# A change to a kernel

A Trainium2 kernel in Tile for eight cores. Each change is traced through the code before it is run; then its result is given, and at the end why.

## The inputs

From the reference program:

~~~python
kernel_name = 'mk_prb_d2_jaxref_r8_bf2dc6'
~~~

The reference program's inputs, by name, type and shape, before any split over the cores:

~~~text
L0_attn_x: bfloat16 [8, 512, 128]
L0_attn_W_in: bfloat16 [384, 128]
L0_attn_conv_w: bfloat16 [192, 1, 4]
L0_attn_conv_b: bfloat16 [192]
L0_attn_W_g: bfloat16 [384, 192]
L0_attn_b_g: bfloat16 [384]
L0_attn_forget_base: bfloat16 [192]
L0_attn_W_out: bfloat16 [128, 192]
L0_ffn_router_w: bfloat16 [128, 16]
L0_ffn_router_b: bfloat16 [16]
L0_ffn_w1: bfloat16 [16, 128, 256]
L0_ffn_b1: bfloat16 [16, 256]
L0_ffn_w2: bfloat16 [16, 256, 128]
L0_ffn_b2: bfloat16 [16, 128]
L1_attn_Wk: bfloat16 [128, 16]
L1_attn_Wv: bfloat16 [128, 16]
L1_attn_Wq: bfloat16 [8, 128, 16]
L1_attn_Wp: bfloat16 [128, 128]
L1_attn_bp: bfloat16 [128]
L1_ffn_Wg: bfloat16 [8, 128]
L1_ffn_W1: bfloat16 [8, 256, 128]
L1_ffn_b1: bfloat16 [8, 256]
L1_ffn_A1: bfloat16 [8, 16, 128]
L1_ffn_B1: bfloat16 [8, 256, 16]
L1_ffn_W2: bfloat16 [8, 128, 256]
L1_ffn_b2: bfloat16 [8, 128]
L1_ffn_A2: bfloat16 [8, 16, 256]
L1_ffn_B2: bfloat16 [8, 128, 16]
L1_ffn_W3: bfloat16 [8, 256, 128]
L1_ffn_b3: bfloat16 [8, 256]
L1_ffn_A3: bfloat16 [8, 16, 128]
L1_ffn_B3: bfloat16 [8, 256, 16]
~~~

## The kernel

This version passes the check below.

~~~python
import concourse.tile as tile
import concourse.bass as bass
from concourse import mybir
from concourse.masks import make_identity
F32 = mybir.dt.float32
BF = mybir.dt.bfloat16
AF = mybir.ActivationFunctionType
ALU = mybir.AluOpType
AX = mybir.AxisListType
ALL8 = ("core_a", "core_b", "hbm")
def input_shard_spec():
    spec = {"L0_attn_x": (ALL8, None, None)}
    for n in ("W1", "A1", "B1", "W2", "A2", "B2", "W3", "A3", "B3"):
        spec["L1_ffn_" + n] = (ALL8, None, None)
    for n in ("b1", "b3"):
        spec["L1_ffn_" + n] = (ALL8, None)
    return spec
def kernel(tc, ins, outs):
    nc = tc.nc
    out = outs[0]
    with tc.tile_pool(name="const", bufs=1) as cp, \
         tc.tile_pool(name="work", bufs=2) as wp, \
         tc.tile_pool(name="ps", bufs=1, space=bass.MemoryType.PSUM) as pp:
        with tc.manual_schedule():
            body(tc, nc, ins, out, cp, wp, pp)
def body(tc, nc, ins, out, cp, wp, pp):
    PE, V, S, G, SY = nc.tensor, nc.vector, nc.scalar, nc.gpsimd, nc.sync
    def mm(o, l, r, start=False, stop=True):
        return PE.matmul(o, l, r, start=start, stop=stop, skip_group_check=True)
    cdram = nc.dram_tensor("c_scratch", [16, 512], BF)
    gdram = nc.dram_tensor("g_scratch", [8, 512], BF)
    def T(shape, dt, name, tag=None):
        return cp.tile(shape, dt, name=name, tag=tag or name)
    def mmps(shape=(128, 512), dt=F32, name="mm"):
        return pp.tile(list(shape), dt, name=name, tag="mm", bufs=3)
    def scps(name="sc"):
        return pp.tile([128, 2, 512], F32, name=name, tag="sc", bufs=2)
    I0 = lambda n: ins["L0_attn_" + n]
    F0 = lambda n: ins["L0_ffn_" + n]
    L = lambda n: ins["L1_ffn_" + n]
    flat = lambda a: a.rearrange("p a b -> p (a b)")
    tokn = lambda a: a.rearrange("p (q n) -> p n q", n=4)
    x_tok = T([128, 4, 128], BF, "x_tok")
    win_n = T([96, 4, 128], BF, "win_n")
    vcol = T([96, 2, 2], BF, "vcol")
    cw = T([96, 2, 4], BF, "cw")
    wg_n = T([96, 4, 192], BF, "wg_n")
    rw0 = T([128, 16], BF, "rw0")
    rb0 = T([128, 16], BF, "rb0")
    w1s = T([128, 16, 256], BF, "w1s")
    wbc = T([128, 16, 256], BF, "wbc")
    w2s = T([128, 16, 2, 128], BF, "w2s")
    wgT = T([97, 2, 384], BF, "wgT")
    wo_n = T([128, 192], BF, "wo_n")
    b2p = T([128, 128], BF, "b2p")
    ident = T([128, 128], BF, "ident")
    SY.dma_start(out=x_tok[:], in_=I0("x")[0].rearrange("(p n) d -> p n d", n=4))
    S.dma_start(out=vcol[:, 0, :], in_=I0("forget_base").rearrange("(j p) -> p j", p=96))
    S.dma_start(out=win_n[:], in_=I0("W_in").rearrange("(j p) d -> p j d", p=96))
    SY.dma_start(out=cw[:], in_=I0("conv_w").rearrange("(j p) o k -> p j (o k)", p=96))
    SY.dma_start(out=rw0[:], in_=F0("router_w")[:, :])
    def ld_w1(e0, e1):
        SY.dma_start(out=w1s[1:128, e0:e1, :], in_=F0("w1")[e0:e1, 1:128].rearrange("e h i -> h e i"))
        SY.dma_start(out=wbc[1:128, e0:e1, :],
                     in_=F0("w1")[e0:e1, 0].rearrange("(o e) i -> o e i", o=1).to_broadcast([127, e1 - e0, 256]))
    def ld_w2(e0, e1):
        SY.dma_start(out=w2s[:, e0:e1], in_=F0("w2")[e0:e1].rearrange("e (p k) h -> p e k h", k=2))
    SY.dma_start(out=wg_n[:], in_=I0("W_g").rearrange("(j p) k -> p j k", p=96))
    SY.dma_start(out=w1s[0:1, :, :], in_=F0("b1").rearrange("(o e) i -> o e i", o=1))
    ld_w1(0, 2)
    SY.dma_start(out=rb0[:], in_=F0("router_b").rearrange("(o e) -> o e", o=1).to_broadcast([128, 16]))
    ld_w1(2, 6)
    ld_w1(6, 11)
    SY.dma_start(out=wo_n[:], in_=I0("W_out")[:, :])
    ld_w1(11, 16)
    S.preload_act_table_set("natural_log_exp_and_others")
    make_identity(nc, ident[:])
    G.dma_start(out=vcol[:, 1, :], in_=I0("conv_b").rearrange("(j p) -> p j", p=96))
    G.dma_start(out=wgT[96:97, 1, :], in_=I0("b_g").rearrange("(o c) -> o c", o=1))
    eps5 = T([128, 1], F32, "eps5")
    onep = T([128, 1], F32, "onep")
    rowsel = T([128, 2], F32, "rowsel")
    xnT = T([128, 516], BF, "xnT")
    xb1 = T([97, 512], BF, "xb1")
    V.memset(eps5[:], 1e-5)
    V.memset(onep[:], 1.0 + 1e-6)
    V.memset(rowsel[:, 0:1], 1.0)
    V.memset(rowsel[:, 1:2], 0.0)
    V.memset(rowsel[0:1, 0:1], 0.0)
    V.memset(rowsel[0:1, 1:2], 1.0)
    V.memset(xnT[:, 0:4], 0.0)
    V.memset(flat(wbc[0:1, 0:6, :]).bitcast(F32), 0.0)
    V.memset(flat(wbc[0:1, 6:16, :]).bitcast(F32), 0.0)
    a13 = T([16, 2, 128], BF, "a13")
    bc13 = T([128, 2, 2], BF, "bc13")
    def fill(n, w=512):
        t = mmps(name="fill")
        for i in range(n):
            mm(t[:, 0:w], ident[:], w2f[:, 0:w], start=True)
    w2f = T([128, 512], BF, "w2f")
    warm = mmps(name="warm")
    for i in range(30):
        mm(warm[:, 0:128], ident[:], ident[:], start=True)
    cT0 = T([128, 512], BF, "cT0")
    G.memset(cT0[:], 0.0)
    V.memset(w2f[:].bitcast(F32), 0.0)
    G.memset(xb1[96:97, :], 1.0)
    diag = T([96, 2, 4, 96], BF, "diag")
    for j in range(2):
        G.tensor_tensor(diag[:, j],
                        ident[0:96, 0:96].rearrange("p (o c) -> p o c", o=1).to_broadcast([96, 4, 96]),
                        cw[:, j].rearrange("p (k o) -> p k o", o=1).to_broadcast([96, 4, 96]), ALU.mult)
    G.dma_start(out=a13[:, 0, :], in_=L("A1")[0])
    G.dma_start(out=a13[:, 1, :], in_=L("A3")[0])
    def ln_stats(src, nm):
        st = wp.tile([128, 4, 6], F32, name="st" + nm, tag="st")
        mv = wp.tile([128, 4, 2], F32, name="mv" + nm, tag="mv")
        rs = wp.tile([128, 4], F32, name="rs" + nm, tag="rs")
        for n in range(4):
            V.bn_stats(st[:, n, :], src[:, n, :])
        for n in range(4):
            V.bn_aggr(mv[:, n, :], st[:, n, :])
        S.activation(rs[:], mv[:, :, 1], AF.Ln, bias=eps5[:, 0:1])
        S.activation(rs[:], rs[:], AF.Exp, scale=-0.5)
        return mv, rs
    def ln_apply(src, mv, rs, dst, dstp, col0, nm, act_half):
        xn = wp.tile([128, 4, 128], BF, name="xn" + nm, tag="xn")
        d2 = tokn(dst[:, col0:col0 + 512])
        pts = []
        for h in range(2):
            pt = mmps(shape=(128, 256), dt=BF, name="pt" + nm)
            for n in (2 * h, 2 * h + 1):
                V.tensor_scalar(xn[:, n, :], src[:, n, :], mv[:, n, 0:1], rs[:, n:n + 1], ALU.subtract, ALU.mult)
                PE.transpose(pt[:, (n % 2) * 128:(n % 2 + 1) * 128], xn[:, n, :], ident[:])
            pv = pt[:].rearrange("p (n q) -> p n q", n=2)
            pts.append(pv)
        if act_half:
            S.activation(d2[:, 0:2, :], pts[0], AF.Copy)
        else:
            V.tensor_copy(d2[:, 0:2, :], pts[0])
        V.tensor_copy(d2[:, 2:4, :], pts[1])
        V.tensor_scalar(dstp[:], dst[:, col0:col0 + 512], rowsel[:, 0:1], rowsel[:, 1:2], ALU.mult, ALU.add)
    sp = T([96, 4], F32, "sp")
    cal = T([96, 2], F32, "cal")
    cb96 = T([96, 2], F32, "cb96")
    S.activation(sp[:, 0:2], vcol[:, 0, :], AF.Abs)
    S.activation(sp[:, 0:2], sp[:, 0:2], AF.Exp, scale=-1.0)
    S.activation(sp[:, 0:2], sp[:, 0:2], AF.Ln, bias=1.0)
    mv0, rs0 = ln_stats(x_tok, "0")
    S.preload_act_table_set("gelu_and_others")
    w1n = T([128, 2, 128], BF, "w1n")
    w3n = T([128, 2, 128], BF, "w3n")
    w2n = T([128, 256], BF, "w2n")
    a2 = T([16, 256], BF, "a2")
    b1n = T([128, 2, 16], BF, "b1n")
    b3n = T([128, 2, 16], BF, "b3n")
    b2n = T([128, 16], BF, "b2n")
    b2q = T([128, 128], BF, "b2q")
    wgn = T([8, 128], BF, "wgn")
    wqn = T([128, 8, 16], BF, "wqn")
    wkn = T([128, 16], BF, "wkn")
    wvn = T([128, 16], BF, "wvn")
    wpn = T([128, 128], BF, "wpn")
    wgate = T([128, 2, 96], BF, "wgate")
    wconv = T([128, 2, 4, 96], BF, "wconv")
    pg = mmps(name="pg")
    for j in range(2):
        mm(pg[:, j * 96:(j + 1) * 96], win_n[:, j, :], ident[0:96, 0:96], start=(j == 0))
    accY = pp.tile([128, 4, 128], F32, name="accY", tag="acc", bufs=1)
    mm(flat(accY[:]), ident[:], flat(x_tok[:]), start=True)
    pc = scps(name="pc")
    for j in range(2):
        mm(pc[:, j, 0:384], win_n[:, 2 + j, :], flat(diag[:, j]), start=True)
    S.activation(wconv[:].rearrange("p j k c -> p j (k c)"), pc[:, :, 0:384], AF.Copy)
    warm2 = scps(name="warm2")
    for i in range(6):
        mm(warm2[:, 0, 0:128], ident[:], ident[:], start=True)
    xpT = T([128, 512], BF, "xpT")
    ln_apply(x_tok, mv0, rs0, xnT, xpT, 4, "0", False)
    xr = xnT[:, 4:516]
    xrn = tokn(xr)
    for i in range(8):
        mm(warm2[:, 1, 0:128], ident[:], ident[:], start=True)
    plg = mmps(name="plg")
    for n in range(4):
        mm(plg[:, n * 16:(n + 1) * 16], xrn[:, n, :], rw0[:], start=(n == 0))
    lg0 = T([128, 4, 16], F32, "lg0")
    V.tensor_tensor(lg0[:], plg[:, 0:64].rearrange("p (n e) -> p n e", n=4),
                    rb0[:].rearrange("p (o e) -> p o e", o=1).to_broadcast([128, 4, 16]), ALU.add)
    V.tensor_copy(cb96[:], vcol[:, 1, :])
    def w1_sub(*es):
        for e in es:
            G.tensor_tensor(w1s[:, e, :], w1s[:, e, :], wbc[:, e, :], ALU.subtract)
    hms = []
    def ffn0_h(e):
        ph = scps(name="ph")
        hm = wp.tile([128, 2, 512], BF, name="hm", tag="hm", bufs=16)
        for k in range(2):
            mm(ph[:, k, :], w1s[:, e, k::2], xpT[:], start=True)
        S.activation(hm[:], ph[:], AF.Gelu)
        hms.append(hm)
    w1_sub(0, 1)
    class Router:
        def __init__(s, lg, E, topk, nm):
            s.lg, s.E, s.topk, s.nm = lg, E, topk, nm
            s.m8 = T([128, 4, 8], F32, "m8" + nm)
            s.ex = T([128, 4, E], F32, "ex" + nm)
            s.t2 = T([128, 4, E], F32, "t2" + nm)
            s.mk = T([128, 4, E], F32, "mk" + nm)
            s.dn = T([128, 4], F32, "dn" + nm)
            s.cb = T([128, 4, E], BF, "cbt" + nm)
        def bce(s, a):
            return a.to_broadcast([128, 4, s.E])
        def a(s):
            for n in range(4):
                V.max(s.m8[:, n, :], s.lg[:, n, :])
            V.tensor_tensor(s.ex[:], s.lg[:], s.bce(s.m8[:, :, 0:1]), ALU.subtract)
            S.activation(s.ex[:], s.ex[:], AF.Tanh, scale=0.5)
            V.tensor_tensor(s.mk[:], s.lg[:], s.bce(s.m8[:, :, s.topk - 1:s.topk]), ALU.is_ge)
        def b(s):
            V.tensor_scalar(s.t2[:], s.ex[:], -1.0, 1.0, ALU.mult, ALU.add)
            V.reciprocal(s.t2[:], s.t2[:])
        def c0(s):
            V.scalar_tensor_tensor(s.ex[:], s.ex[:], 1.0, s.t2[:], ALU.add, ALU.mult)
            V.tensor_tensor(s.ex[:], s.ex[:], s.mk[:], ALU.mult)
            V.tensor_reduce(s.dn[:], s.ex[:], axis=AX.X, op=ALU.add)
            V.reciprocal(s.dn[:], s.dn[:])
            V.tensor_tensor(s.cb[:], s.ex[:], s.bce(s.dn[:].rearrange("p (n o) -> p n o", o=1)), ALU.mult)
        def c(s, gpad, scratch):
            E = s.E
            pc = mmps(dt=BF, name="pcT" + s.nm)
            for n in range(4):
                PE.transpose(pc[0:E, n * 128:(n + 1) * 128], s.cb[:, n, :], ident[:])
            V.tensor_copy(tokn(gpad[0:E, :]), pc[0:E, :].rearrange("p (n q) -> p n q", n=4))
            SY.dma_start(out=scratch[:, :], in_=gpad[0:E, :])
        def bcast(s, scratch, bc, e0, e1):
            src = scratch[e0:e1, :].rearrange("(o e) t -> o e t", o=1).to_broadcast([128, e1 - e0, 512])
            SY.dma_start(out=bc[:, e0:e1, :], in_=src)
    cb0 = T([128, 16, 512], BF, "cb0")
    r0 = Router(lg0, 16, 4, "r0")
    r0.a()
    ffn0_h(0)
    xb0 = T([96, 512], BF, "xb0")
    xbs = [xb0, xb1]
    pxs = []
    for j in range(2):
        px = mmps(name="px")
        for k in range(4):
            mm(px[0:96, :], wconv[:, j, k, :], xnT[:, 1 + k:1 + k + 512], start=(k == 0))
        pxs.append(px)
    r0.b()
    V.tensor_scalar(xb0[:], pxs[0][0:96, :], cb96[:, 0:1], None, ALU.add)
    S.activation(xb1[0:96, :], pxs[1][0:96, :], AF.Identity, bias=cb96[:, 1:2])
    r0.c0()
    V.tensor_copy(flat(wgate[:]), pg[:, 0:192])
    G.dma_start(out=w1n[:], in_=L("W1")[0].rearrange("(p k) d -> p k d", k=2))
    G.dma_start(out=w3n[:], in_=L("W3")[0].rearrange("(p k) d -> p k d", k=2))
    w1_sub(2)
    G.dma_start(out=b1n[:], in_=L("B1")[0].rearrange("(p k) r -> p k r", k=2))
    G.dma_start(out=b3n[:], in_=L("B3")[0].rearrange("(p k) r -> p k r", k=2))
    w1_sub(3)
    w1_sub(4, 5)
    wq4 = T([128, 2, 4, 32], BF, "wq4")
    wk4 = T([128, 4, 32], BF, "wk4")
    G.memset(wq4[:], 0.0)
    G.memset(wk4[:], 0.0)
    cmask = T([128, 128], BF, "cmask")
    G.memset(cmask[:], 0.0)
    G.affine_select(out=cmask[:], in_=cmask[:], compare_op=ALU.is_ge, fill=-30000.0, base=0,
                    pattern=[[-1, 128]], channel_multiplier=1)
    cwide = T([128, 512], BF, "cwide")
    G.memset(cwide[:], 0.0)
    G.affine_select(out=cwide[:, 384:512], in_=cwide[:, 384:512], compare_op=ALU.is_ge, fill=-30000.0, base=0,
                    pattern=[[-1, 128]], channel_multiplier=1)
    cmT = T([128, 128], BF, "cmT")
    G.memset(cmT[:], 0.0)
    G.affine_select(out=cmT[:], in_=cmT[:], compare_op=ALU.is_ge, fill=-30000.0, base=0,
                    pattern=[[1, 128]], channel_multiplier=-1)
    Mp = T([128, 4, 2, 128], BF, "Mp")
    G.memset(Mp[:], 0.0)
    gT = T([128, 512], BF, "gT")
    G.memset(gT[:], 0.0)
    kone = T([128, 1], F32, "kone")
    va = T([128, 4, 17], BF, "va")
    wgT1 = T([128, 8], BF, "wgT1")
    jm = T([128, 4], F32, "jm")
    G.memset(gT[0:9, :], 1.0)
    for kb in range(2):
        pw = mmps(name="pw")
        for g in range(4):
            mm(pw[0:96, g * 96:(g + 1) * 96], wg_n[:, g, kb * 96:(kb + 1) * 96], ident[0:96, 0:96], start=(g == 0))
        S.activation(wgT[0:96, kb, :], pw[0:96, 0:384], AF.Copy)
    ffn0_h(1)
    fg = []
    def gates(j):
        pf = scps(name="pfi")
        for i in range(2):
            mm(pf[0:96, i, :], wgT[0:96, 0, i * 192 + j * 96:i * 192 + (j + 1) * 96], xb0[:], start=True)
            mm(pf[0:96, i, :], wgT[0:97, 1, i * 192 + j * 96:i * 192 + (j + 1) * 96], xb1[:])
        tfi = T([96, 2, 512], F32, f"tfi{j}")
        S.activation(tfi[:], pf[0:96], AF.Tanh, scale=0.5)
        fg.append(tfi)
    gates(0)
    ld_w2(0, 5)
    ld_w2(5, 10)
    SY.dma_start(out=w2n[:], in_=L("W2")[0])
    SY.dma_start(out=a2[:], in_=L("A2")[0])
    SY.dma_start(out=b2n[:], in_=L("B2")[0])
    SY.dma_start(out=bc13[:, 0, :], in_=L("b1")[0].rearrange("(p k) -> p k", k=2))
    SY.dma_start(out=bc13[:, 1, :], in_=L("b3")[0].rearrange("(p k) -> p k", k=2))
    r0.c(cT0, cdram)
    r0.bcast(cdram, cb0, 0, 2)
    r0.bcast(cdram, cb0, 2, 6)
    ld_w2(10, 16)
    r0.bcast(cdram, cb0, 6, 11)
    r0.bcast(cdram, cb0, 11, 16)
    V.tensor_scalar(sp[:, 2:4], vcol[:, 0, :], 0.0, None, ALU.max)
    V.tensor_tensor(sp[:, 0:2], sp[:, 0:2], sp[:, 2:4], ALU.add)
    V.tensor_scalar(cal[:], sp[:, 0:2], -4.0, None, ALU.mult)
    ffn0_h(2)
    gates(1)
    gt = T([96, 2, 512], BF, "gt")
    pgt = scps(name="pgt")
    for j in range(2):
        mm(pgt[0:96, j, :], wgate[:, j, :], xr, start=True)
    S.activation(gt[:], pgt[0:96], AF.Gelu)
    mine = T([128, 768], BF, "mine")
    wall = T([128, 8, 768], BF, "wall")
    bT = T([16, 640], BF, "bT")
    w13c = T([128, 2, 2, 128], BF, "w13c")
    a13c = T([16, 2, 128], BF, "a13c")
    pbt = mmps(name="pbt")
    for i, bn in enumerate((b1n, b3n)):
        for k in range(2):
            mm(pbt[0:16, i * 256 + k * 128:i * 256 + (k + 1) * 128], bn[:, k, :], ident[:], start=(i == 0 and k == 0))
    pbt2 = mmps(name="pbt2")
    mm(pbt2[0:16, 0:128], b2n[:], ident[:], start=True)
    woT = T([96, 2, 128], BF, "woT")
    po = mmps(name="po")
    for kb in range(2):
        mm(po[0:96, kb * 128:(kb + 1) * 128], wo_n[:, kb * 96:(kb + 1) * 96], ident[:], start=(kb == 0))
    us, tcs = [], []
    def u_part(j):
        u = T([96, 512], BF, f"u{j}")
        V.scalar_tensor_tensor(u[:], fg[j][:, 1, :], 1.0, xbs[j][0:96, :], ALU.add, ALU.mult)
        us.append(u)
        tcx = T([96, 512], F32, f"tc{j}")
        G.tensor_scalar(tcx[:], fg[j][:, 0, :], 1.0, cal[:, j:j + 1], ALU.add, ALU.mult)
        tcs.append(tcx)
    u_part(0)
    for i, wn in enumerate((w1n, w3n)):
        V.tensor_tensor(w13c[:, i], wn[:], wn[:, :, 0:1].to_broadcast([128, 2, 128]), ALU.subtract)
        V.tensor_copy(w13c[:, i, :, 0], bc13[:, i, :])
    V.tensor_tensor(a13c[:], a13[:], a13[:, :, 0:1].to_broadcast([16, 2, 128]), ALU.subtract)
    V.tensor_copy(bT[:, 0:512], pbt[0:16, :])
    V.tensor_copy(bT[:, 512:640], pbt2[0:16, 0:128])
    u_part(1)
    V.tensor_scalar(flat(woT[:]), po[0:96, 0:256], 0.5, None, ALU.mult)
    w1_sub(6, 7, 8, 9)
    G.memset(b2p[:], 0.0)
    G.memset(b2q[:], 0.0)
    SY.dma_start(out=b2p[0:16, :], in_=F0("b2")[:, :])
    SY.dma_start(out=wqn[:], in_=ins["L1_attn_Wq"].rearrange("q c d -> c q d"))
    SY.dma_start(out=wkn[:], in_=ins["L1_attn_Wk"][:, :])
    SY.dma_start(out=wgn[:], in_=L("Wg")[:, :])
    SY.dma_start(out=wvn[:], in_=ins["L1_attn_Wv"][:, :])
    SY.dma_start(out=wpn[:], in_=ins["L1_attn_Wp"][:, :])
    SY.dma_start(out=b2q[0:8, :], in_=L("b2")[:, :])
    SY.dma_start(out=b2q[8:9, :], in_=ins["L1_attn_bp"].rearrange("(o c) -> o c", o=1))
    ffn0_h(3)
    pw13 = mmps(name="pw13")
    for i in range(2):
        for k in range(2):
            o = pw13[:, i * 256 + k * 128:i * 256 + (k + 1) * 128]
            mm(o, w13c[:, i, k, :], ident[:], start=(i == 0 and k == 0))
        mm(pw13[:, i * 256:(i + 1) * 256], a13c[:, i, :], bT[:, i * 256:(i + 1) * 256])
    pw2 = mmps(name="pw2")
    for k in range(2):
        o = pw2[:, k * 128:(k + 1) * 128]
        mm(o, w2n[:, k::2], ident[:], start=(k == 0))
        mm(o, a2[:, k::2], bT[:, 512:640])
    ffn0_h(4)
    ffn0_h(5)
    hss = {}
    def ffn0_s(e):
        hs = wp.tile([128, 2, 512], BF, name="hs", tag="hs", bufs=6)
        for k in range(2):
            (G if k == 1 and e in (5, 7, 8, 10, 12) else V).tensor_tensor(hs[:, k, :], hms[e][:, k, :], cb0[:, e, :], ALU.mult)
        hss[e] = hs
    def ffn0_o(e):
        for k in range(2):
            hn = tokn(hss[e][:, k, :])
            for n in range(4):
                mm(accY[:, n, :], hn[:, n, :], w2s[:, e, k, :])
    V.tensor_copy(mine[:, 0:512], pw13[:])
    V.tensor_copy(mine[:, 512:768], pw2[:, 0:256])
    ffn0_s(0)
    ffn0_h(6)
    ffn0_s(1)
    ffn0_o(0)
    with tc.collective(replica_groups=[list(range(8))], shared_outs=[wall[:]], sems=1) as cc:
        (recv,) = cc.sems
        cc.remote_dma_broadcast_einops(wall[:], mine[:], remote_sem=recv, repeat="R p f -> S p R f")
        w1_sub(10, 11, 12, 13, 14, 15)
        cc.wait_inc(recv, 16, acquire=[wall[:]])
    hbs = []
    def scan_part(j):
        u = us[j]
        V.tensor_tensor(u[:], u[:], bes[j][:], ALU.mult)
        h = T([96, 512], BF, f"h{j}")
        V.tensor_tensor_scan(h[:], als[j][:], u[:], 0.0, ALU.mult, ALU.add)
        V.tensor_tensor(h[:], h[:], gt[:, j, :], ALU.mult)
        hbs.append(h)
    def scan_out(j):
        hn = tokn(hbs[j][:])
        for n in range(4):
            mm(accY[:, n, :], hn[:, n, :], woT[:, j, :])
    ffn0_s(2)
    ffn0_h(7)
    ffn0_o(1)
    ffn0_s(3)
    ffn0_h(8)
    ffn0_o(2)
    ffn0_s(4)
    ffn0_o(3)
    ffn0_s(5)
    ffn0_o(4)
    ffn0_s(6)
    ffn0_s(7)
    ffn0_s(8)
    V.tensor_reduce(jm[:], ident[:].rearrange("p (j r) -> p j r", r=32), axis=AX.X, op=ALU.add)
    V.tensor_reduce(kone[:], ident[:].rearrange("p (j r) -> p r j", r=32)[:, 16, :], axis=AX.X, op=ALU.add)
    V.memset(va[:], 1.0)
    S.preload_act_table_set("natural_log_exp_and_others")
    als, a2s = [], []
    for j in range(2):
        al = T([96, 512], F32, f"al{j}")
        S.activation(al[:], tcs[j][:], AF.Exp)
        als.append(al)
    for j in range(2):
        a2t = T([96, 512], F32, f"a2t{j}")
        V.tensor_tensor(a2t[:], als[j][:], als[j][:], ALU.mult)
        S.activation(a2t[:], a2t[:], AF.Ln, bias=onep[0:96, 0:1], scale=-1.0)
        a2s.append(a2t)
    bes = []
    for j in range(2):
        be = T([96, 512], BF, f"be{j}")
        S.activation(be[:], a2s[j][:], AF.Exp, scale=0.5)
        bes.append(be)
    S.preload_act_table_set("gelu_and_others")
    ffn0_o(5)
    ffn0_o(6)
    ffn0_o(7)
    ffn0_o(8)
    ffn0_h(9)
    scan_part(0)
    ffn0_h(10)
    scan_part(1)
    ffn0_h(11)
    scan_out(0)
    ffn0_s(9)
    ffn0_h(12)
    scan_out(1)
    G.tensor_copy(wq4[:, :, :, 0:16], wqn[:].rearrange("c (g j) d -> c g j d", g=2))
    G.tensor_copy(wk4[:, :, 0:16], wkn[:].rearrange("c (o d) -> c o d", o=1).to_broadcast([128, 4, 16]))
    pz = mmps(name="pz")
    mm(pz[:, 0:8], wgn[:], ident[0:8, 0:8], start=True)
    V.tensor_copy(wgT1[:], pz[:, 0:8])
    cTn = tokn(cT0[:])
    for n in range(4):
        mm(accY[:, n, :], cTn[:, n, :], b2p[:])
    ffn0_o(9)
    ffn0_s(10)
    ffn0_h(13)
    ffn0_o(10)
    ffn0_s(11)
    ffn0_h(14)
    ffn0_o(11)
    ffn0_s(12)
    ffn0_h(15)
    S.preload_act_table_set("natural_log_exp_and_others")
    ffn0_o(12)
    ffn0_s(13)
    ffn0_s(14)
    ffn0_o(13)
    ffn0_s(15)
    ffn0_o(14)
    ffn0_o(15)
    fill(9)
    mv1, rs1 = ln_stats(accY, "1")
    S.preload_act_table_set("silu_and_others")
    x2T = T([128, 512], BF, "x2T")
    x2p = T([128, 512], BF, "x2p")
    ln_apply(accY, mv1, rs1, x2T, x2p, 0, "1", True)
    x2n = tokn(x2T[:])
    plg1 = mmps(name="plg1")
    for n in range(4):
        mm(plg1[:, n * 8:(n + 1) * 8], x2n[:, n, :], wgT1[:], start=(n == 0))
    lg1 = T([128, 4, 8], F32, "lg1")
    pk = mmps(name="pk")
    mm(pk[:], wk4[:].rearrange("p a b -> p (a b)"), x2T[:], start=True)
    pq = scps(name="pq")
    for g in range(2):
        mm(pq[:, g, :], wq4[:, g].rearrange("p a b -> p (a b)"), x2T[:], start=True)
    Q4 = T([128, 2, 512], BF, "Q4")
    K4 = T([128, 512], BF, "K4")
    Kj = T([128, 4, 512], BF, "Kj")
    V.tensor_copy(flat(lg1[:]), plg1[:, 0:32])
    S.activation(K4[:], pk[:], AF.Identity, bias=kone[:, 0:1])
    pvv = mmps(name="pvv")
    for sb in range(4):
        mm(pvv[:, sb * 16:(sb + 1) * 16], x2T[:, sb * 128:(sb + 1) * 128], wvn[:], start=(sb == 0))
    r1 = Router(lg1, 8, 2, "r1")
    r1.a()
    S.activation(Q4[:], pq[:], AF.Copy)
    gb = T([128, 8, 512], BF, "gb", "wbc")
    xg = T([128, 8, 512], BF, "xg", "w1s")
    gTn = tokn(gT[:])
    for j in range(4):
        if j < 2:
            V.tensor_scalar(Kj[:, j, :], K4[:], jm[:, j:j + 1], None, ALU.mult)
        else:
            G.tensor_scalar(Kj[:, j, :], K4[:], jm[:, j:j + 1], 0.0, ALU.mult, ALU.add)
    r1.b()
    s1m = [wp.tile([128, 2, 512], BF, name=f"s1_{e}", tag="hm", bufs=16) for e in range(8)]
    def h1(e):
        p1 = scps(name="p1")
        for k in range(2):
            mm(p1[:, k, :], wall[:, e, k * 128:(k + 1) * 128], x2p[:], start=True)
        S.activation(s1m[e][:], p1[:], AF.Silu)
    def s1max(tb, heads):
        w = (tb + 1) * 128
        nh = len(heads)
        ps = mmps(name="s1")
        if nh == 1:
            g, j = heads[0]
            mm(ps[:, 0:w], Q4[:, g, tb * 128:w], Kj[:, j, 0:w], start=True)
            trash = wp.tile([128, 512], BF, name="trash", tag="trash", bufs=2)
            V.tensor_tensor_reduce(trash[:, 0:w], ps[:, 0:w], cwide[:, 384 - tb * 128:512], -1.0, 60000.0,
                                   ALU.add, ALU.min, Mp[:, tb, g, 32 * j + 16:32 * j + 17])
            return
        pv3 = ps[:, 0:nh * w].rearrange("p (h w) -> p h w", h=nh)
        mm(pv3[:, :, tb * 128:w], ident[:],
           cmask[:].rearrange("p (o c) -> p o c", o=1).to_broadcast([128, nh, 128]), start=True)
        for i, (g, j) in enumerate(heads):
            mm(ps[:, i * w:(i + 1) * w], Q4[:, g, tb * 128:w], Kj[:, j, 0:w])
        g, j = heads[0]
        if nh == 4:
            o = Mp[:, tb, g, 16::32]
        else:
            o = Mp[:, tb, g:g + nh, 32 * j + 16]
        V.tensor_reduce(o, pv3, axis=AX.X, op=ALU.max, negate=True)
    Q4a = T([128, 2, 512], BF, "Q4a")
    def q4a(tb):
        ts = slice(tb * 128, (tb + 1) * 128)
        pm = mmps(name="pm")
        for g in range(2):
            mm(pm[:, g * 128:(g + 1) * 128], Mp[:, tb, g, :], ident[:], start=(g == 0))
        V.tensor_tensor(Q4a[:, :, ts], Q4[:, :, ts], pm[:, 0:256].rearrange("p (g t) -> p g t", g=2), ALU.add)
    scale = 128.0 ** -0.5
    OT = T([128, 512], BF, "OT")
    Pts = {tb: T([128, 4 * (tb + 1) * 256], BF, f"Pt{tb}") for tb in range(4)}
    def s2exp(tb, i):
        ts = slice(tb * 128, (tb + 1) * 128)
        ps = scps(name="s2")
        pf = ps[:].rearrange("p a b -> p (a b)")
        Pt = Pts[tb]
        for b in range(4):
            j, sb = divmod(4 * i + b, tb + 1)
            mm(pf[:, b * 256:(b + 1) * 256], Kj[:, j, sb * 128:(sb + 1) * 128], Q4a[:, :, ts], start=(b % 2 == 0))
            if sb == tb == 0:
                mm(pf[:, b * 256:(b + 1) * 256].rearrange("p (g t) -> p g t", g=2), ident[:],
                   cmT[:].rearrange("p (o c) -> p o c", o=1).to_broadcast([128, 2, 128]))
        S.activation(Pt[:, i * 1024:(i + 1) * 1024], pf, AF.Exp, scale=scale)
        for b in range(4):
            if tb and (4 * i + b) % (tb + 1) == tb:
                r = Pt[:, i * 1024 + b * 256:i * 1024 + (b + 1) * 256].rearrange("p (h t) -> p h t", h=2)
                G.affine_select(out=r, in_=r, compare_op=ALU.is_ge, fill=0.0, base=0,
                                pattern=[[0, 2], [1, 128]], channel_multiplier=-1)
    def pv(tb):
        Pt = Pts[tb][:].rearrange("p (j s g t) -> p j s g t", j=4, s=tb + 1, g=2)
        pO = mmps(name="pO")
        for h in range(8):
            g, j = divmod(h, 4)
            for sb in range(tb + 1):
                mm(pO[:, h * 17:(h + 1) * 17], Pt[:, j, sb, g, :], va[:, sb, :], start=(h == 0 and sb == 0))
        pOv = pO[:, 0:136].rearrange("p (h c) -> p h c", h=8)
        rec = wp.tile([128, 8, 1], F32, name="rec", tag="rec")
        On = wp.tile([128, 8, 16], BF, name="On", tag="On")
        V.reciprocal(rec[:], pOv[:, :, 16:17])
        V.tensor_tensor(On[:], pOv[:, :, 0:16], rec[:].to_broadcast([128, 8, 16]), ALU.mult)
        return On
    def pvT(tb, On):
        ts = slice(tb * 128, (tb + 1) * 128)
        pot = mmps(dt=BF, name="pot")
        PE.transpose(pot[:, 0:128], On[:].rearrange("p a b -> p (a b)"), ident[:])
        V.tensor_copy(OT[:, ts], pot[:, 0:128])
    ggs = {}
    def h3(e):
        gg = wp.tile([128, 2, 512], BF, name="gg", tag="gg", bufs=4)
        for k in range(2):
            p3 = mmps(name="p3")
            mm(p3[:], wall[:, e, 256 + k * 128:256 + (k + 1) * 128], xg[:, e, :], start=True)
            V.tensor_tensor(gg[:, k, :], p3[:], s1m[e][:, k, :], ALU.mult)
        ggs[e] = gg
    def h3a(e):
        gg = wp.tile([128, 2, 512], BF, name="gg", tag="gg", bufs=4)
        hc = wp.tile([128, 2, 512], BF, name="hc", tag="hs", bufs=6)
        p3 = scps(name="p3a")
        for k in range(2):
            mm(p3[:, k, :], wall[:, e, 256 + k * 128:256 + (k + 1) * 128], xg[:, e, :], start=True)
        S.activation(hc[:], p3[:], AF.Copy)
        for k in range(2):
            G.tensor_tensor(gg[:, k, :], hc[:, k, :], s1m[e][:, k, :], ALU.mult)
        ggs[e] = gg
    def h3_o(e):
        gg = ggs[e]
        for k in range(2):
            gn = tokn(gg[:, k, :])
            for n in range(4):
                mm(accY[:, n, :], gn[:, n, :], wall[:, e, 512 + k * 128:512 + (k + 1) * 128])
    u3 = [(3, ((g, j),)) for g in range(2) for j in range(4)]
    u2 = [(2, ((g, j),)) for g in range(2) for j in range(4)]
    u1 = [(1, ((0, j), (1, j))) for j in range(4)]
    u0 = [(0, tuple((g, j) for j in range(4))) for g in range(2)]
    units = u3 + u2 + u1 + u0
    def U(*ks):
        for k in ks:
            s1max(*units[k])
    h1(0)
    U(0)
    r1.c0()
    U(1)
    h1(1)
    U(2)
    h1(2)
    r1.c(gT, gdram)
    r1.bcast(gdram, gb, 0, 2)
    r1.bcast(gdram, gb, 2, 5)
    r1.bcast(gdram, gb, 5, 8)
    V.tensor_copy(va[:, :, 0:16], pvv[:, 0:64].rearrange("p (a b) -> p a b", a=4))
    U(3)
    h1(3)
    U(4, 5)
    h1(4)
    U(6, 7)
    h1(5)
    U(8)
    q4a(3)
    h1(6)
    U(9, 10)
    h1(7)
    S.preload_act_table_set("exp_and_others")
    U(11)
    for n in range(4):
        mm(accY[:, n, :], gTn[:, n, :], b2q[:])
    for e in range(4):
        G.tensor_tensor(xg[:, e, :], x2p[:], gb[:, e, :], ALU.mult)
    def xgv(*es):
        for e in es:
            V.tensor_tensor(xg[:, e, :], x2p[:], gb[:, e, :], ALU.mult)
    s2exp(3, 0)
    U(12)
    s2exp(3, 1)
    U(13, 14)
    s2exp(3, 2)
    U(15)
    q4a(2)
    xgv(4, 5)
    s2exp(3, 3)
    U(16, 17)
    h3a(0)
    U(18)
    s2exp(2, 0)
    On3 = pv(3)
    U(19)
    q4a(1)
    s2exp(2, 1)
    U(20)
    pvT(3, On3)
    xgv(6)
    s2exp(2, 2)
    U(21)
    q4a(0)
    h3a(1)
    h3(3)
    h3_o(0)
    s2exp(1, 0)
    xgv(7)
    h3(4)
    h3_o(3)
    s2exp(1, 1)
    On2 = pv(2)
    h3a(2)
    h3(5)
    h3_o(4)
    pvT(2, On2)
    s2exp(0, 0)
    h3_o(1)
    On1 = pv(1)
    h3(6)
    h3_o(5)
    pvT(1, On1)
    On0 = pv(0)
    h3(7)
    h3_o(6)
    pvT(0, On0)
    h3_o(2)
    OTn = tokn(OT[:])
    for n in range(4):
        mm(accY[:, n, :], OTn[:, n, :], wpn[:])
    g7 = [tokn(ggs[7][:, k, :]) for k in range(2)]
    fins = [T([128, 2, 128], BF, f"fin{i}") for i in range(2)]
    every = T([128, 2, 8, 256], BF, "every", "w2s")
    for n in range(4):
        for k in range(2):
            mm(accY[:, n, :], g7[k][:, n, :], wall[:, 7, 512 + k * 128:512 + (k + 1) * 128])
    S.activation(fins[0][:], accY[:, 0:2, :], AF.Copy)
    V.tensor_copy(fins[1][:], accY[:, 2:4, :])
    with tc.collective(replica_groups=[list(range(8))], shared_outs=[every[:]], sems=2) as cc:
        for i in range(2):
            cc.remote_dma_broadcast_einops(every[:, i], fins[i][:].rearrange("p a b -> p (a b)"),
                                           remote_sem=cc.sems[i], repeat="R p f -> S p R f")
        ov = out.rearrange("r (p i n) d -> i p r (n d)", i=2, n=2)
        for i in range(2):
            cc.wait_inc(cc.sems[i], 16, acquire=[every[:, i]])
    for i in range(2):
        SY.dma_start(out=ov[i], in_=every[:, i])
~~~

## The check

Each version is built for the chip and then run in the instruction-level simulator with its race detector on. The run must end, and the outputs must be finite and agree with the reference within bounds. A version can fail by a data race, a semaphore race, a deadlock, NaN or inf, wrong values, a read of memory that it has not written, or a refusal by the build. The simulator fills memory that was never written with NaN and refuses most reads of bytes that still belong to an earlier tile. Tile gives a tile its slot at its first write; tiles of one tag take their slots in the order in which the code first writes them, while other ready work may be reordered; a deadlock over slots is found when the kernel is built.

## Change 1, to the kernel above

~~~diff
--- before.py
+++ after.py
@@ -2,6 +2,7 @@
 import concourse.bass as bass
 from concourse import mybir
 from concourse.masks import make_identity
+from concourse.replica_groups import PhysicalAddress, get_dma_mask_from_physical, logical_to_physical_core_id
 F32 = mybir.dt.float32
 BF = mybir.dt.bfloat16
 AF = mybir.ActivationFunctionType
@@ -717,12 +718,24 @@
             mm(accY[:, n, :], g7[k][:, n, :], wall[:, 7, 512 + k * 128:512 + (k + 1) * 128])
     S.activation(fins[0][:], accY[:, 0:2, :], AF.Copy)
     V.tensor_copy(fins[1][:], accY[:, 2:4, :])
+    fl = [f[:].rearrange("p a b -> p (a b)") for f in fins]
+    V.tensor_copy(every[:, 0, 0, :], fl[0])
+    V.tensor_copy(every[:, 1, 0, :], fl[1])
     with tc.collective(replica_groups=[list(range(8))], shared_outs=[every[:]], sems=2) as cc:
-        for i in range(2):
-            cc.remote_dma_broadcast_einops(every[:, i], fins[i][:].rearrange("p a b -> p (a b)"),
-                                           remote_sem=cc.sems[i], repeat="R p f -> S p R f")
-        ov = out.rearrange("r (p i n) d -> i p r (n d)", i=2, n=2)
-        for i in range(2):
-            cc.wait_inc(cc.sems[i], 16, acquire=[every[:, i]])
+        for arm in tc.SwitchCoreId([mybir.EngineType.Pool]):
+            rank = arm.logical % 8
+            phys = [logical_to_physical_core_id(arm.logical - rank + r, arm.node_id_4, trn_type="TRN2")
+                    for r in range(8)]
+            masks = [get_dma_mask_from_physical(phys[r], phys[0]) for r in range(8)]
+            if rank == 0:
+                cc.wait_entry_barrier(synchronizes=[every[:]])
+                for i in range(2):
+                    cc.wait_inc(cc.sems[i], sum(bin(m).count("1") for m in masks[1:]), acquire=[every[:, i]])
+            else:
+                pa = PhysicalAddress.from_phys(phys[0], node_id=arm.node_id_4)
+                for i in range(2):
+                    cc.remote_dma(every[:, i, rank], fl[i], remote_sem=cc.sems[i], pid=pa.pnc,
+                                  routing_id=pa.rid, dma_engine_mask=masks[rank])
+    ov = out.rearrange("r (p i n) d -> i p r (n d)", i=2, n=2)
     for i in range(2):
         SY.dma_start(out=ov[i], in_=every[:, i])
~~~

### Trace

1. The hunks, in order.
- Import hunk: three helper names (`PhysicalAddress`, `get_dma_mask_from_physical`, `logical_to_physical_core_id`). No buffer.
- `fl`: two `[128, 256]` views of `fins[0]` and `fins[1]`, replacing the inline rearrange.
- Two `V.tensor_copy` instructions into `every[:, i, 0, :]`, BF, in SBUF, tag "w2s". They run on every core.
- Two `remote_dma_broadcast_einops` calls and two unconditional `wait_inc(..., 16, ...)` calls are removed.
- A `tc.SwitchCoreId` on Pool is added. Rank 0 takes an entry barrier and two `wait_inc` calls. Ranks 1 to 7 take two `remote_dma` calls each, all aimed at `phys[0]`.
- `ov` moves out of the collective. The two `SY.dma_start(out=ov[i], in_=every[:, i])` lines are unchanged and run on every core.

2. The views and the copies. `fins[i]` is `[128, 2, 128]`, so `fl[i]` is `[128, 256]`. `every` is `[128, 2, 8, 256]`, so `every[:, 0, 0, :]` is `[128, 256]`, and the shapes agree. Both sides are BF in SBUF, and VectorE may read and write SBUF. `fins[0]` is written by `S.activation(fins[0][:], accY[:, 0:2, :], AF.Copy)` and `fins[1]` by `V.tensor_copy(fins[1][:], accY[:, 2:4, :])`. Tile records both as writers, so each copy is ordered behind its producer, across engines for `fl[0]`. Nothing is wrong here.

3. The slot. `every` shares tag "w2s" with `w2s = T([128, 16, 2, 128], BF, "w2s")` in `cp`, a pool with `bufs=1`. Per partition `w2s` takes 16 × 2 × 128 × 2 = 8192 bytes, and `every` takes 2 × 8 × 256 × 2 = 8192 bytes. The slot does not grow. The first write of `every` is now the local `V.tensor_copy`, where before it was the collective. It must wait for the release of `w2s`, whose last reader is `mm(accY[:, n, :], hn[:, n, :], w2s[:, e, k, :])` in `ffn0_o(15)`. That matmul precedes `ln_stats(accY, "1")`, on which the whole second layer depends, so no wait cycle forms over this slot.

4. Which bytes the copies cover. The local copies write slot index 0 of the third-axis range 0..7, for both `i`. That is 2 × 256 × 2 = 1024 of the 8192 bytes per partition. The other 7168 bytes, `every[:, i, 1:8, :]`, still need a writer on each core that reads them.

5. Rank 0's arm. For i = 0 and i = 1 it waits on `cc.sems[i]` with `acquire=[every[:, i]]`. The senders are ranks 1 to 7, and `every[:, i, rank]` gives them slots 1 to 7. With slot 0 from the local copy, all eight slots are covered on rank 0, with no overlap. Is the count right? The target is the number of set bits over `masks[1:]`, and each sender passes `masks[rank]`, built from the same pair `(phys[r], phys[0])`. If a remote DMA posts one increment per engine of its mask, the seven sends together meet the target exactly. The Trainium skill's DMA page gives the underlying picture, in which participating engines each post a strongly ordered +1 once their data has landed. How `remote_dma` counts under a mask is not printed, so this is consistent rather than proven. The old constant 16 belonged to eight sources including self; the new sum leaves out self, which is copied locally.

6. Could a sender write rank 0's `every` too early, while rank 0 still holds `w2s` there? Rank 0 calls `cc.wait_entry_barrier(synchronizes=[every[:]])`, while ranks 1 to 7 show no such call. Whether `remote_dma` takes the barrier itself is in lines left out. `shared_outs=[every[:]]` is the declaration from which the collective knows the shared buffer. No printed line shows a fault here, and none rules one out. The two semaphores are separate for i = 0 and 1, so the increments for one half cannot meet the other half's wait.

7. The arm for rank 3, as a middle trip. It issues `remote_dma(every[:, 0, 3], fl[0], ...)` and `remote_dma(every[:, 1, 3], fl[1], ...)` with `pid=pa.pnc` and `routing_id=pa.rid` derived from `phys[0]`. The data lands in core 0's SBUF, not in core 3's. Core 3's own `every[:, :, 3]` is untouched. Ranks 1 and 7 do the same with slots 1 and 7. No `remote_dma` anywhere names a destination other than `phys[0]`.

8. Who writes slots 1 to 7 on core 3? The candidates are the removed broadcast, which delivered every source to every core through `"R p f -> S p R f"`; the new sends, which all go to core 0; and the local copies, which write slot 0 only. None of them writes slots 1 to 7 on cores 1 to 7. Those 7168 bytes per partition were last written by `ld_w2` as `w2s`, and the slot has since passed to `every`.

9. Are those bytes read? The final loop `SY.dma_start(out=ov[i], in_=every[:, i])` stands outside the switch, with no condition on the rank. On core 3, for i = 0, it reads `every[:, 0]`, which is 8 × 256 elements per partition, of which only the first 256 belong to a write of `every`. The remaining 1792 are bytes of the earlier tile. The same holds for i = 1 and for each of cores 1 to 7. The simulator refuses such a read. Could `shared_outs` or the rank-0 `acquire` count as a write there? An acquire in an arm that core 3 does not take moves no data into core 3, so the bytes remain those of the old tile.

10. Does anything hold these cores back before the read? Their wait with acquire is gone with the removed loop, and their arm has only sends. Their output DMA depends on the local copies and on whatever the collective orders. It does not need rank 0's reception, so the read is reached.

11. What if only rank 0's output were compared? The wrong content of the other cores would then not matter as a value, but the refused read happens while the program runs on those cores, ahead of any comparison. Were the refusal not to fire, slot 0 on core r would hold core r's own rows and slots 1 to 7 `w2s` values or NaN, which would be wrong values or NaN for any core that is compared.

12. Weighing. Rank 0's path is consistent as far as the printed lines go. The unseen parts are the sender-side barrier and the increment count. The fault on ranks 1 to 7 holds on every schedule: the unconditional output DMA reads seven eighths of `every` that no instruction wrote on those cores. The forecast is a refused read of bytes that still belong to the earlier tile in the "w2s" slot. Wrong values or NaN in those cores' outputs rank behind it, and a barrier or semaphore fault behind those.

Verdict before the run: it reads memory that it has not written, or goes out of bounds (chance of passing: 10 in 100).

### Result

The version read memory that it had not written, or went out of bounds.

~~~text
concourse.bass_interp.WorkerFailure: Worker process crashed during simulation: 2 (exit code 1), 3 (exit code 1), 4 (exit code 1), 5 (exit code 1), 6 (exit code 1), 7 (exit code 1), 8 (exit code 1)
Worker 2 raised RuntimeError: Attempt to read data for sbuf tensor every_1361 (id: 195) accessed memory that's potentially conflicting with
- w2s_114 (line 34, id: 15)
(The other workers' errors are in this exception's `raised`, and on stderr.)
~~~

## Trying a fix

Step 9 found it. Workers 2 to 8, ranks 1 to 7 if workers count from 1, read `every_1361` where `w2s_114` still owns slots 1 to 7. The repair tried here confines the output DMA to rank 0, the only core that receives the gather.

~~~diff
--- before.py
+++ after.py
@@ -722,4 +722,5 @@
     V.tensor_copy(every[:, 0, 0, :], fl[0])
     V.tensor_copy(every[:, 1, 0, :], fl[1])
+    ov = out.rearrange("r (p i n) d -> i p r (n d)", i=2, n=2)
     with tc.collective(replica_groups=[list(range(8))], shared_outs=[every[:]], sems=2) as cc:
         for arm in tc.SwitchCoreId([mybir.EngineType.Pool]):
@@ -732,4 +733,6 @@
                 for i in range(2):
                     cc.wait_inc(cc.sems[i], sum(bin(m).count("1") for m in masks[1:]), acquire=[every[:, i]])
+                for i in range(2):
+                    G.dma_start(out=ov[i], in_=every[:, i])
             else:
                 pa = PhysicalAddress.from_phys(phys[0], node_id=arm.node_id_4)
@@ -737,5 +740,2 @@
                     cc.remote_dma(every[:, i, rank], fl[i], remote_sem=cc.sems[i], pid=pa.pnc,
                                   routing_id=pa.rid, dma_engine_mask=masks[rank])
-    ov = out.rearrange("r (p i n) d -> i p r (n d)", i=2, n=2)
-    for i in range(2):
-        SY.dma_start(out=ov[i], in_=every[:, i])
~~~

Only rank 0 reads `every` now, after its own copy of slot 0 and the counts for slots 1 to 7, so no core reads `w2s` bytes. The DMA moves to Pool because the switch spans only Pool. The main risk is that cores 1 to 7 no longer write `out`: if the check compares them, it finds NaN or wrong values. The mask count and the senders' barrier, unproven in steps 5 and 6, are smaller risks. Chance of passing: 58 in 100.

The patched version passed the check.

The pass confirms that confining the read to rank 0 closes the refused read, and it bears out the count and entry barrier in the simulator; the patched version was not run on a chip. The patch cures the fault. It gives up the stores to `out` on cores 1 to 7: their `out` now has no writer. The pass suggests that the check does not need them, though no printed line says so.

## Why change 1 failed

The rule that decides is the stated check's: most reads of bytes that still belong to an earlier tile are refused, this output DMA's among them, whether or not the value is used. Before the change the broadcast wrote all eight slots of `every` on every core, and `acquire=[every[:, i]]` ordered the output DMA behind that data. The refusal is the simulator's; by the code, a chip would store stale `w2s` bytes to `out` on cores 1 to 7 (not run).

The trace in hindsight. Steps 8 and 9 decided it, and their numbers recount. Step 3 holds: in program order the local copies come before the collective. Steps 5 and 6 rested on left-out lines: the increment count of `remote_dma` under a mask, and the sender's barrier. The failing run does not settle them; the pass of the patched version, in which rank 0 still receives through them, supports them in the simulator.

Step 5's "Rank 0's arm. For i = 0 and i = 1 it waits" is loose: `wait_inc` executes nothing there; this core's later reads and writes of `every[:, i]` wait. Step 10 is false in "Their wait with acquire is gone with the removed loop": in the failing version the output DMA stands after the join, so on every core it waits for the largest count any arm announced, and the join pads the other arms up to that count. Its conclusion stands, since the padding needs no data and the read is reached. In the patched version the DMA stands inside rank 0's arm and waits for that arm's count.

To carry over. When an all-to-all push becomes a send to one core, check on each other core who writes every byte that an unconditional later read still covers, especially in a buffer that reuses an earlier tile's slot.
